# Audio tower: normalised convolution, decayed linear attention, expert-choice feed-forward

A Trainium2 kernel in raw Bass, and a series of changes to it. Each change is traced through the code, then its result is given.

Every engine walks the same list `ORDER` once per iteration and does its own share of each stage: `A` for a new batch, `S`, `T` and `V` (attention) for the batch before it, and `C` for the batch two behind. The tensor engine forms convolutions, window sums, projections and attention products in one-bank PSUM tensors such as `pa`, `ps`, `po` and `pst`, and the vector engine, among others, reads them back. Stage `T` builds eleven running states per batch in `state`, and stage `V` combines two of them, or one for the first chunk, with the masked scores `P` for each of six chunks. A second loop then sends the selected rows through the experts and adds the weighted results into the output rows by indirect DMA. All ordering between engines is by semaphores; most of the first loop's thresholds come from `b.count(per, k, back)`, which computes them from the batch number.

## The inputs

The reference program's inputs, by name, type and shape:

~~~text
x: float32 [16, 750, 64]
L0_tok_kernel: float32 [9, 64, 128]
L0_tok_bias: float32 [128]
L0_attn_Wqkv: float32 [128, 384]
L0_attn_bqkv: float32 [384]
L0_attn_Wout: float32 [128, 128]
L0_attn_bout: float32 [128]
L0_attn_ln_gamma: float32 [128]
L0_attn_ln_beta: float32 [128]
L0_attn_decay_logits: float32 [8]
L0_ffn_W_router: float32 [128, 32]
L0_ffn_b_router: float32 [32]
L0_ffn_W_up: float32 [8, 128, 341]
L0_ffn_b_up: float32 [8, 341]
L0_ffn_W_down: float32 [32, 341, 128]
L0_ffn_b_down: float32 [32, 128]
~~~

## The kernel

This version passes the check below. Parts that the changes do not touch are left out, as marked.

~~~python
import concourse.bass as bass
from concourse import mybir
from contextlib import ExitStack
def audio_tower_kernel(nc, x_cols, x_rows, tok_w, tok_b, w_qkv, b_qkv, w_out, b_out, ln_g, ln_b, decay,
                       w_router, b_router, w_up, b_up, w_down, b_down, out):
    f32, bf16, f16 = mybir.dt.float32, mybir.dt.bfloat16, mybir.dt.float16
    i32, u16 = mybir.dt.int32, mybir.dt.uint16
    ALU, ACT, AX = mybir.AluOpType, mybir.ActivationFunctionType, mybir.AxisListType
    TAPS, CIN, D = tok_w.shape
    NB = x_cols.shape[0] - 1
    XW = x_cols.shape[2]
    C, NC = x_rows.shape[1], x_rows.shape[2]
    LP = NC * C
    LO = XTOKENS - TAPS + 1
    REAL = LO - (NC - 1) * C
    H = decay.shape[0]
    E = D // H
    E1 = E + 1
    N = NB * LO
    NP = NB * LP
    NJ = NB * NC
    NE = w_router.shape[1]
    NG = w_up.shape[0]
    GS = NE // NG
    F = w_up.shape[2]
    CAP = N // NE
    FC = 114
    SL = 128
    SLOT0, GOT, PUT = (0, 128, 254), (128, 128, 117), (128, 126, 117)
    SLOTS = SLOT0[2] + SL
    ROW = D + NE
    SEG = 128 // NE
    KEYS = NP // SEG
    DVE_KEYS = 1476
    ACT_HALF = SEG * (KEYS - DVE_KEYS) / 2
    NH = NC // 2
    HALF = [(0, NH), (NH, NC)]
    HC = C // 2
    QH = LP // 2
    SG = 3
    TK = 2 * NC - 1
    WIN = NH * D
    LAM = 1.0 / (1.0 + 1e-07)
    EPS_W, EPS_LN, EPS_DEN = 1e-07, 1e-05, 1e-05
    assert GS == 4 and C == 128 and NC == 2 * SG and XW >= LP + TAPS - 2 and CAP * NE == N
    assert 3 * FC == F + 1 and sum(PUT) == CAP and 0 < REAL <= C
    ctx = ExitStack()
    with ctx:
        ctx.enter_context(nc.allow_low_precision(reason="the search's counts are whole numbers up to 2048, exact in float16"))
        def sb(name, shape, dt=f32):
            return ctx.enter_context(nc.sbuf_tensor(name, shape, dt))
        def pb(name):
            return ctx.enter_context(nc.psum_tensor(name, [128, 512], f32))
        def sem(name):
            return ctx.enter_context(nc.semaphore(name))
        rows = nc.dram_tensor("token_rows", (NP, ROW), f32, kind="Internal").ap()
# ... lines 57 to 69 left out
        lam_row = sb("lam_row", [128, H])
        steps = sb("steps", [128, SG + 1, H])
        powers = sb("powers", [128, SG + 1, H])
        esteps = sb("esteps", [HC, SG, 2, H])
        epst = sb("epst", [HC, SG, 2, H])
        lam_diag = sb("lam_diag", [128, H, E])
        lam_seg = sb("lam_seg", [128, 1])
        blk = sb("blk", [128, H * E1])
        causal = sb("causal", [C, HC])
        expo = sb("expo", [128, 3, NC])
        padneg = sb("padneg", [C, 1])
        xT = sb("xT", [128, 2, XW])
        xr = sb("xr", [C, 2, NC, CIN])
        sq = sb("sq", [C, NC, CIN])
        tsum = sb("tsum", [C, NC + 1])
        wnorm = sb("wnorm", [C, 4, NC])
        y = sb("y", [C, NC, D])
        hres = sb("hres", [C, NC, D])
        st1 = sb("st1", [C, NC, 6])
# ... lines 89 to 93 left out
        tqk = sb("tqk", [128, 2, LP])
        eqk = sb("eqk", [128, 2, LP])
        f = sb("f", [128, 2, 2, 2, QH])
        qb = sb("qb", [128, 2, 2, 4, QH])
        kd = sb("kd", [128, 2, 2, NC, 2, HC])
        kt = sb("kt", [C, 2, NC, D])
        sv = sb("sv", [C, 2, NC, H, E1])
        vm = sb("vm", [C, 2, NC, 2, H * E1])
        P = sb("P", [C, 2, 2, 4, HC])
        state = sb("state", [128, 2 * NC, H * E1])
        den = sb("den", [HC, 2, 2 * H])
        o = sb("o", [HC, 2, NC, 2 * D])
        oT = sb("oT", [128, LP])
        z = sb("z", [C, NC, D])
        zsq = sb("zsq", [C, NC, D])
        ss2 = sb("ss2", [C, NC])
        ve2 = sb("ve2", [C, NC])
        rs2 = sb("rs2", [C, NC])
        hb = sb("hb", [C, 2, NC, D])
# ... lines 113 to 183 left out
        S = {n: sem(n) for n in names}
# ... lines 185 to 195 left out
            def __init__(self, m, par):
                self.m, self.par = m, par
            def count(self, per, k, back=0):
                return self.m * (2 * per) + (per * (self.par - back) + k)
            def index(self):
                return self.m * 2 + self.par
        def BEFORE(b):
            return Batch(b.m, 0) if b.par else Batch(b.m - 1, 1)
        def AFTER(b):
            return Batch(b.m + 1, 0) if b.par else Batch(b.m, 1)
        def need(eng, s, value):
            if isinstance(value, int) and value <= 0:
                return
            eng.wait_ge(S[s] if isinstance(s, str) else s, value)
        def chunks(half):
            return range(*HALF[half])
        def hold(eng, s, value):
            if isinstance(value, int) and value <= 0:
                return
            eng.wait_ge(S[s] if isinstance(s, str) else s, value)
            eng.sem_inc(S["held_sync" if eng is nc.sync else "held_pool" if eng is nc.gpsimd else "held_act"])
        ORDER = [("A", "ts"), ("C", "o0"), ("A", "conv0"), ("T", 0), ("S", 0), ("A", "sq"), ("A", "win"), ("T", 1),
                 ("C", "w0"), ("A", "w"), ("T", 2), ("A", "x"), ("C", "o1"), ("C", "z0"), ("T", 3), ("C", "out"),
                 ("A", "scale"), ("S", 1), ("A", "h0"), ("C", "zq0"), ("A", "rl0"), ("A", "dq"), ("C", "w1"),
                 ("C", "z1"), ("C", "s0"), ("T", 4), ("A", "conv1"), ("A", "st0"), ("C", "zq1"), ("A", "dk"),
                 ("T", 5), ("C", "s1"), ("A", "h1"), ("V", 0), ("S", 2), ("A", "st1"), ("V", 1), ("C", "zg0"),
                 ("S", 3), ("A", "hn0"), ("A", "hn1"), ("C", "zg1"), ("A", "rl1"), ("T", 6), ("V", 2), ("A", "dv"),
                 ("A", "hnT0"), ("A", "hnT1"), ("S", 4), ("A", "q0"), ("T", 7), ("C", "h20"), ("A", "q1"),
                 ("C", "h21"), ("C", "st0"), ("C", "st1"), ("T", 8), ("A", "k0"), ("A", "fq0"), ("V", 3),
                 ("A", "k1"), ("A", "fq1"), ("A", "fk0"), ("T", 9), ("C", "hn0"), ("A", "fk1"), ("S", 5),
                 ("A", "v0"), ("A", "v1"), ("C", "hn1"), ("V", 4), ("C", "t0"), ("T", 10), ("C", "max"),
                 ("A", "vs"), ("C", "t1"), ("A", "kt0"), ("C", "rows"), ("A", "hb"), ("C", "ex"), ("C", "r0"),
                 ("C", "r1"), ("A", "kt1"), ("V", 5), ("C", "soft")]
        PEEL_IN, TAIL = 4, 2
        QK = ("q0", "q1", "k0", "k1")
        assert ORDER.index(("C", "h21")) < ORDER.index(("A", "hb"))
        def run(eng, part):
            def iteration(M, p, a, b, c):
                before = Batch(M, 0) if p else Batch(M - 1, 1)
                batch = {"A": Batch(M, p), "S": before, "T": before, "V": before, "C": Batch(M - 1, p)}
                for stage, what in ORDER:
                    if {"A": a, "S": b, "T": b, "V": b, "C": c}[stage]:
                        part(stage, what, batch[stage])
# ... lines 239 to 245 left out
        SEG_BANKS = [pa[0], pa[1], ps[0], ps[1], po, pst]
        GROUPS, GC = len(SEG_BANKS), KEYS // len(SEG_BANKS)
        EARLY = KEYS - GC
        assert GC == 4 * C and (GROUPS - 1) * 4 * SEG <= (NB - 1) * NC
        class Expert:
            def __init__(self, m, k):
                self.m, self.k = m + k // 4, k % 4
                self.par = k % 2
            def count(self, per, k, back=0):
                return self.m * (4 * per) + (per * (self.k - back) + k)
            def half(self, back=0):
                return self.m * 2 + (self.k // 2 + 1 - back)
            def index(self):
                return self.m * 4 + self.k
# ... lines 260 to 262 left out
        UP, DOWN = ("up0", "up1", "up2"), ("down0", "down1", "down2")
        BEHIND = {"I": 0, "F": 2, "D": 3}
        def run2(eng, part):
            def iteration(M, p, on):
                for stage, what in ORDER2:
                    k = p - BEHIND[stage]
                    if on[stage]:
                        part(stage, what, Expert(M, k) if k >= 0 else Expert(M - 1, k + 4))
            for i in range(4):
                iteration(0, i, {stage: i >= back for stage, back in BEHIND.items()})
            with eng.Fori(1, NE // 4) as M:
                for p in range(4):
                    iteration(M, p, {stage: True for stage in BEHIND})
            for i in range(max(BEHIND.values())):
                iteration(NE // 4, i, {stage: i < back for stage, back in BEHIND.items()})
        def last(b):
            return isinstance(b.m, int) and b.index() == NB - 1
        def first(b):
            return isinstance(b.m, int) and b.index() == 0
# ... lines 282 to 285 left out
            def load_x(b):
                eng.dma_start(xr[:, b.par, :, :], x_rows[b.index(), :, :, :]).then_inc(xr_in[b.par], 16)
                eng.dma_start(xT[:, b.par, :], x_cols[b.index(), :, :]).then_inc(x_in[b.par], 16)
# ... lines 289 to 304 left out
            def store_rows(b):
                hold(eng, "hn2_done", b.count(2, 2))
                hold(eng, "probs_row", b.count(1, 1))
                eng.dma_start(rows[bass.ds(b.index() * LP, LP), :].rearrange("(c p) d -> p c d", p=C),
                              row[:, b.par, :, :]).then_inc(row_out[b.par], 16)
# ... lines 310 to 368 left out
        def _(eng):
            made = [0]
            def step(ins):
                made[0] += 1
                ins.then_inc(S["consts_pool"], 1)
                eng.wait_ge(S["consts_pool"], made[0])
            step(eng.memset(band[:, :, :], 1.0))
            step(eng.affine_select(out=band[:, 0, :], in_=band[:, 0, :], compare_op=ALU.is_ge, fill=0.0, base=0,
                                   pattern=[[-1, C]], channel_multiplier=1))
            step(eng.affine_select(out=band[:, 0, :], in_=band[:, 0, :], compare_op=ALU.is_ge, fill=0.0, base=TAPS - 1,
                                   pattern=[[1, C]], channel_multiplier=-1))
            step(eng.affine_select(out=band[:, 1, :], in_=band[:, 1, :], compare_op=ALU.is_ge, fill=0.0, base=TAPS - 1 - C,
                                   pattern=[[1, C]], channel_multiplier=-1))
            eng.memset(expo[:, 0, :], -0.5).then_inc(S["consts_pool"], 1)
            eng.memset(expo[:, 1, :], 0.5).then_inc(S["consts_pool"], 1)
            eng.memset(expo[:, 2, :], EPS_LN).then_inc(S["consts_pool"], 1)
            made[0] += 3
            step(eng.memset(ident[:, :], 0.0))
            step(eng.affine_select(out=ident[:, :], in_=ident[:, :], compare_op=ALU.not_equal, fill=1.0, base=0,
                                   pattern=[[-1, 128]], channel_multiplier=1))
            assert made[0] == FIRST_CONSTS
            step(eng.iota(steps[:, 0:SG, :], pattern=[[-C, SG], [0, H]], base=0, channel_multiplier=-1,
                          allow_small_or_imprecise_dtypes=True))
            step(eng.memset(steps[:, SG, :], float(SG * C)))
            step(eng.iota(esteps[:, :, :, :], pattern=[[-C, SG], [-HC, 2], [0, H]], base=0, channel_multiplier=-1,
                          allow_small_or_imprecise_dtypes=True))
# ... lines 395 to 401 left out
            eng.memset(vm[:, :, :, :, :], 0.0).then_inc(S["zero_done"], 1)
            eng.memset(causal[:, :], 1.0).then_inc(S["consts_pool"], 1)
            eng.memset(padneg[:, :], 0.0).then_inc(S["consts_pool"], 1)
            made[0] += 2
            step(eng.memset(blk[:, :], 1.0))
# ... lines 407 to 418 left out
            def late_constants():
                step(eng.memset(same_expert[:, :], 0.0))
                for k in range(-3, 4):
                    step(eng.affine_select(out=same_expert[:, :], in_=same_expert[:, :], compare_op=ALU.not_equal,
                                           fill=1.0, base=NE * k, pattern=[[-1, 128]], channel_multiplier=1))
                eng.memset(onesb[:, :], 1.0).then_inc(S["consts_pool"], 1)
                eng.memset(chunkb[:, :], float(C)).then_inc(S["consts_pool"], 1)
                eng.memset(mask[:, :], 0.0).then_inc(S["consts_pool"], 1)
                eng.memset(target[:, :], float(CAP) - ACT_HALF).then_inc(S["consts_pool"], 1)
                eng.tensor_scalar(half_expert[:, :], same_expert[:, :], -0.5, None, ALU.mult).then_inc(S["consts_pool"], 1)
                made[0] += 5
                for m in (above, upto, before):
# ... lines 431 to 442 left out
            def part(stage, what, b):
                if (stage, what) == ("A", "w"):
                    need(eng, "wsum_sb", b.count(1, 1))
                    need(eng, "scale_step", b.count(3, 1, back=1))
                    eng.tensor_tensor(wnorm[:, 1, :], wnorm[:, 0, :], expo[:, 1, :], ALU.pow).then_inc(S["wnorm_done"], 1)
                if (stage, what) == ("A", "st1"):
                    need(eng, "ve1_done", b.count(1, 1))
                    need(eng, "hn_done", b.count(2, 2, back=1))
                    eng.tensor_tensor(rs1[:, :], ve1[:, :], expo[:, 0, :], ALU.pow).then_inc(S["rs1_done"], 1)
                if (stage, what) == ("C", "o0") and first(b):
                    late_constants()
                if (stage, what) == ("C", "s1"):
                    need(eng, "zs_done", b.count(2, 2))
                    need(eng, "zg_done", b.count(2, 2, back=1))
                    eng.tensor_tensor(ve2[:, :], ss2[:, :], expo[:, 2, :], ALU.add).then_inc(S["ve2_done"], 1)
                    need(eng, "ve2_done", b.count(1, 1))
                    eng.tensor_tensor(rs2[:, :], ve2[:, :], expo[:, 0, :], ALU.pow).then_inc(S["rs2_done"], 1)
                if (stage, what) == ("C", "st1"):
                    need(eng, "ve3_done", b.count(1, 1))
                    need(eng, "hn2_done", b.count(2, 2, back=1))
                    eng.tensor_tensor(rs3[:, :], ve3[:, :], expo[:, 0, :], ALU.pow).then_inc(S["rs3_done"], 1)
                    need(eng, "rs3_done", b.count(1, 1))
                    eng.tensor_tensor(mr3[:, :], mv3[:, :], rs3[:, :], ALU.mult).then_inc(S["mr3_done"], 1)
            run(eng, part)
            eng.wait_ge(S["keys_done"], 3)
# ... lines 468 to 472 left out
            def part2(stage, what, e):
# ... lines 474 to 483 left out
                if (stage, what) == ("D", "out"):
                    hold(eng, "yw_done", e.count(2, 2))
                    hold(eng, y_out, e.count(48, 0))
                    for t in range(3):
                        n = PUT[t]
                        eng.indirect_dma_start(
                            out=out_rows, out_offset=bass.IndirectOffsetOnAxis(ap=idx[0:n, e.k, t:t + 1], axis=0),
                            in_=yw[0:n, e.par, t, :], in_offset=None, compute_op=ALU.add).then_inc(y_out, 16)
            run2(eng, part2)
        @block.scalar
        def _(eng):
            eng.wait_ge(S["decay_in"], 16)
            eng.activation(lam_row[:, :], lam_row_in[:, :], ACT.Exp, scale=-1.0).then_inc(S["lam_exp"], 1)
            def part(stage, what, b):
                if (stage, what) == ("C", "z0") and last(b):
# ... lines 499 to 588 left out
            def count_signs(keys, nbits, steps_before, counts_before):
                with eng.Fori(0, nbits // 2) as r:
                    for k in range(2):
                        hold(eng, "bit_step", r * 6 + (steps_before + 2 + 3 * k))
                        eng.activation(signs, keys[:, DVE_KEYS:], ACT.Sign, scale=-1.0, bias=cand[:, :],
                                       accum_out=sign_sum[:, :]).then_inc(S["signs_done"], 1)
# ... lines 595 to 622 left out
        def _(eng):
            eng.wait_ge(S["consts_pool"], FIRST_CONSTS)
            def turn(n):
                eng.wait_ge(S["probs_done"], 2 * NB if n == GROUPS - 1 else 2 * (NB - 1))
                eng.wait_ge(S["consts_pool"], N_CONSTS)
                for k in range(4):
                    j = 4 * (4 * n + k)
                    mm = eng.transpose(SEG_BANKS[n][:, k * C:(k + 1) * C],
                                       probs[:, j:j + 4, :].rearrange("p j e -> p (j e)"), ident[:, :])
                mm.then_inc(S["seg_ps"], 1)
            def part(stage, what, b):
                if (stage, what) == ("C", "z0") and last(b):
                    for n in range(GROUPS - 1):
                        turn(n)
                if (stage, what) == ("A", "win"):
                    need(eng, "tsum_done", b.count(1, 1))
                    need(eng, "kt_sb", b.count(2, 2, back=1))
                    eng.matmul(pa[1][:, WIN:WIN + NC], band[:, 0, :], tsum[:, 0:NC], start=True, stop=False, skip_group_check=True)
                    eng.matmul(pa[1][:, WIN:WIN + NC], band[:, 1, :], tsum[:, 1:NC + 1], start=False, stop=True,
                               skip_group_check=True).then_inc(S["wsum_ps"], 1)
                if (stage, what) in (("A", "conv0"), ("A", "conv1")):
                    half = int(what[4])
                    if first(b):
                        eng.wait_ge(S["wc_in"], 16 * 3)
                    need(eng, x_in[b.par], b.m * 16 + 16)
                    need(eng, "kt_sb", b.count(2, half + 1, back=1))
                    if half:
                        need(eng, "wsum_sb", b.count(1, 1))
                    for c in chunks(half):
                        k = c - HALF[half][0]
                        dst = pa[half][:, k * D:(k + 1) * D]
                        for t in range(4):
                            a = c * C + 2 * t
                            eng.matmul(dst, xT[:, b.par, a:a + C], wc[:, t, :], start=(t == 0), stop=False)
                        a = c * C + TAPS - 2
                        mm = eng.matmul(dst, xT[CIN:128, b.par, a:a + C], wc[CIN:128, 4, :], start=False, stop=True)
                    mm.then_inc(S["conv_ps"], 1)
                if stage == "A" and what in ("hnT0", "hnT1"):
                    half = int(what[-1])
                    if first(b) and half == 0:
                        eng.wait_ge(S["weights_in"], 16 * N_WEIGHTS)
                        eng.wait_ge(S["center_done"], 1)
                        eng.matmul(po[:, 0:3 * D], cen[:, :], wraw[:, :], start=True, stop=True,
                                   skip_group_check=True).then_inc(S["wqkv_ps"], 1)
                    need(eng, "hn_done", b.count(2, half + 1))
                    need(eng, "tanh_done", b.count(NC, HALF[half][1]))
                    for c in chunks(half):
                        k = c - HALF[half][0]
                        mm = eng.transpose(pa[half][:, k * C:(k + 1) * C], hn[:, c, :], ident[:, :])
                    mm.then_inc(S["hnt_ps"], 1)
                if stage == "A" and what in QK:
                    n = QK.index(what)
# ... lines 675 to 711 left out
                if stage == "T":
                    k = what
                    c, u = k // 2, k % 2
                    own = slice(HC * u, HC * u + HC)
                    if k == 0:
                        need(eng, "kt_sb", b.count(2, 2))
                        need(eng, "vs_done", b.count(1, 1))
                    need(eng, "state_done", b.count(TK, k))
                    if k == 2 * SG:
                        eng.matmul(pst[:, 0:H * E1], ident[:, :], state[:, k, :], start=True, stop=False,
                                   skip_group_check=True)
                    eng.matmul(pst[:, 0:H * E1], kt[own, b.par, c, :], sv[own, b.par, c, :, :].rearrange("p h e -> p (h e)"),
                               start=(k == 0), stop=True, skip_group_check=True).then_inc(S["st_ps"], 1)
                if stage == "V":
                    c = what
                    if c == 0:
                        need(eng, vm_in[b.par], b.m * 32 + 32)
                        if first(b):
                            eng.wait_ge(S["wqkv_sb"], 1)
                    need(eng, "o_done", b.count(NC, c))
                    need(eng, "state_done", b.count(TK, 2 * c + 1))
                    for u in range(2):
                        if 2 * c + u:
                            eng.matmul(po[0:HC, u * H * E1:(u + 1) * H * E1], f[:, b.par, 0, u, c * HC:(c + 1) * HC],
                                       state[:, 2 * c + u, :], start=(u == 0 or c == 0), stop=False,
                                       skip_group_check=True)
                    need(eng, "p_done", b.count(NC, c + 1))
                    values = vm[:, b.par, c, :, :].rearrange("p u (g j e) -> p (u g) j e", g=2, j=4)
                    outs = po[0:HC, 0:2 * H * E1].rearrange("p (a j e) -> p a j e", a=4, j=4)
                    for pack, pair in enumerate((slice(0, 4, 3), slice(1, 3))):
                        for j in range(4):
                            mm = eng.matmul(outs[:, pair, j, :], P[:, c % 2, pack, j, :], values[:, pair, j, :],
                                            start=False, stop=(pack == 1 and j == 3), skip_group_check=True)
                    mm.then_inc(S["o_ps"], 1)
                if stage == "C" and what in ("o0", "o1"):
                    half = int(what[-1])
# ... lines 748 to 786 left out
            def sum_hits(value):
                need(eng, "hits_done", value)
                eng.matmul(pst[:, 0:1], same_expert[:, :], hits[:, 0:1], start=True, stop=False)
                need(eng, "signs_done", value)
                eng.matmul(pst[:, 0:1], half_expert[:, :], sign_sum[:, :], start=False, stop=True).then_inc(S["hits_ps"], 1)
# ... lines 792 to 864 left out
        def _(eng):
            eng.memset(qb[:, :, :, :, :], 0.0).then_inc(S["zero_done"], 1)
            eng.memset(tsum[:, NC:NC + 1], 0.0).then_inc(S["decays_done"], 1)
            eng.wait_ge(S["lam_exp"], 1)
            eng.tensor_scalar(lam_row[:, :], lam_row[:, :], 1.0, None, ALU.add).then_inc(S["lam_done"], 1)
            eng.wait_ge(S["lam_done"], 1)
            eng.reciprocal(lam_row[:, :], lam_row[:, :]).then_inc(S["lam_done"], 1)
            def spread_rates():
                eng.wait_ge(S["consts_pool"], FIRST_CONSTS)
                eng.tensor_scalar(cen[:, :], ident[:, :], 1.0 / D, None, ALU.subtract).then_inc(S["center_done"], 1)
                eng.wait_ge(S["powers_done"], 2)
                ones = sv[:, :, :, :, E:E1].rearrange("p a (g s) h e -> p (a g) (s h) e", g=2)
                for k in range(4):
                    eng.tensor_copy(ones[:, k], powers[:, 0:SG, :].rearrange("p s h -> p (s h)").unsqueeze(2)
                                    ).then_inc(S["decays_done"], 1)
                eng.tensor_scalar(epst[:, :, :, :], epst[:, :, :, :], EPS_DEN * float(E) ** 0.5, None, ALU.mult
                                  ).then_inc(S["decays_done"], 1)
                eng.tensor_tensor(lam_diag[:, :, :], ident[:, :].rearrange("p (h e) -> p h e", h=H),
                                  powers[:, SG, :].unsqueeze(2).to_broadcast([128, H, E]), ALU.mult
                                  ).then_inc(S["decays_done"], 1)
                eng.wait_ge(S["decays_done"], 7)
                eng.tensor_reduce(lam_seg[:, :], lam_diag[:, :, :].rearrange("p h e -> p (h e)"), AX.X, ALU.add
                                  ).then_inc(S["decays_done"], 1)
            def center_out():
                eng.wait_ge(S["weights_in"], 16 * N_WEIGHTS)
                eng.tensor_reduce(wmean[:, 0:1], wo[:, :], AX.X, ALU.add).then_inc(S["decays_done"], 1)
                eng.tensor_reduce(wmean[:, 1:2], rowb[:, 2, :], AX.X, ALU.add).then_inc(S["decays_done"], 1)
                eng.wait_ge(S["decays_done"], 10)
                eng.tensor_scalar(wmean[:, :], wmean[:, :], 1.0 / D, None, ALU.mult).then_inc(S["decays_done"], 1)
                eng.wait_ge(S["decays_done"], 11)
                eng.tensor_scalar(wo[:, :], wo[:, :], wmean[:, 0:1], None, ALU.subtract).then_inc(S["center_done"], 1)
                eng.tensor_scalar(rowb[:, 2, :], rowb[:, 2, :], wmean[:, 1:2], None, ALU.subtract).then_inc(S["center_done"], 1)
            def part(stage, what, b):
                if (stage, what) == ("A", "ts"):
                    need(eng, "sq_done", b.count(1, 1))
                    need(eng, "wsum_ps", b.count(1, 1, back=1))
                    eng.tensor_reduce(tsum[:, 0:NC], sq[:, :, :], AX.X, ALU.add).then_inc(S["tsum_done"], 1)
                if (stage, what) == ("A", "w"):
                    need(eng, "wsum_ps", b.count(1, 1))
                    need(eng, "wnorm_done", b.count(1, 1, back=1))
                    eng.tensor_scalar(wnorm[:, 0, :], pa[1][:, WIN:WIN + NC], 0.0, None, ALU.max).then_inc(S["wsum_sb"], 1)
                    if first(b):
                        spread_rates()
                if (stage, what) == ("A", "scale"):
                    need(eng, "wnorm_done", b.count(1, 1))
                    eng.tensor_scalar(wnorm[:, 2, :], wnorm[:, 1, :], EPS_W, None, ALU.add).then_inc(S["scale_step"], 1)
                    need(eng, "scale_step", b.count(3, 1))
                    eng.reciprocal(wnorm[:, 2, :], wnorm[:, 2, :]).then_inc(S["scale_step"], 1)
                    need(eng, "scale_step", b.count(3, 2))
                    need(eng, "tanh_done", b.count(NC, NC, back=1))
                    eng.tensor_scalar(wnorm[:, 3, :], wnorm[:, 2, :], 1.0, LAM, ALU.min, ALU.mult).then_inc(S["scale_step"], 1)
                    if first(b):
                        center_out()
                if (stage, what) in (("A", "h0"), ("A", "h1")):
# ... lines 919 to 921 left out
                    eng.tensor_tensor(y[:, lo:hi, :], y[:, lo:hi, :], rowb[:, 0:1, :].to_broadcast([C, hi - lo, D]),
                                      ALU.add).then_inc(S["ybias_done"], 1)
                if (stage, what) == ("A", "hb"):
                    need(eng, "ybias_done", b.count(2, 2))
# ... lines 926 to 928 left out
                if (stage, what) in (("A", "st0"), ("A", "st1")):
                    half = int(what[2])
                    need(eng, "h_done", b.count(2, half + 1))
                    for c in chunks(half):
                        eng.bn_stats(st1[:, c, :], hres[:, c, :]).then_inc(S["stats1"], 1)
                    if half:
                        base = NC + 3
                        need(eng, "stats1", b.count(base, NC))
                        need(eng, "rs1_done", b.count(1, 1, back=1))
                        eng.tensor_tensor(tmp1[:, 0, :], st1[:, :, 1], st1[:, :, 4], ALU.subtract).then_inc(S["stats1"], 1)
                        eng.scalar_tensor_tensor(out=tmp1[:, 1, :], in0=st1[:, :, 2], scalar=D * EPS_LN, in1=st1[:, :, 5],
                                                 op0=ALU.add, op1=ALU.add).then_inc(S["stats1"], 1)
                        need(eng, "stats1", b.count(base, NC + 1))
                        eng.scalar_tensor_tensor(out=tmp1[:, 2, :], in0=tmp1[:, 0, :], scalar=0.25, in1=tmp1[:, 0, :],
                                                 op0=ALU.mult, op1=ALU.mult).then_inc(S["stats1"], 1)
                        need(eng, "stats1", b.count(base, NC + 3))
                        eng.scalar_tensor_tensor(out=ve1[:, :], in0=tmp1[:, 1, :], scalar=1.0 / D, in1=tmp1[:, 2, :],
# ... lines 946 to 953 left out
                if stage == "A" and what in ("fq0", "fq1", "fk0", "fk1"):
# ... lines 955 to 961 left out
                    eng.scalar_tensor_tensor(out=f[:, b.par, w, u, :], in0=eqk[:, w, cols], scalar=1.0, in1=tqk[:, w, cols],
                                             op0=ALU.min, op1=ALU.add).then_inc(S["f_done"], 1)
                if stage == "A" and what in ("v0", "v1"):
                    half = int(what[-1])
# ... lines 966 to 969 left out
                    eng.tensor_tensor(sv[:, b.par, lo:hi, :, 0:E],
                                      pa[half][:, 0:(hi - lo) * D].rearrange("p (c h e) -> p c h e", h=H, e=E),
                                      rowb[:, 1:2, :].to_broadcast([C, hi - lo, D]).rearrange("p c (h e) -> p c h e", h=H),
                                      ALU.add).then_inc(S["v_sb"], 1)
                if (stage, what) == ("A", "vs"):
                    need(eng, "v_sb", b.count(2, 2))
# ... lines 976 to 980 left out
                if stage == "S":
                    c = what
                    if c == 0 and first(b):
                        eng.wait_ge(S["consts_pool"], ATTENTION_CONSTS)
                    need(eng, "s_ps", b.count(NC, c + 1))
                    need(eng, "o_ps", b.count(NC, c - 1))
                    eng.tensor_tensor(P[:, c % 2, :, :, :].rearrange("p k j t -> p (k j) t"),
                                      ps[c % 2][:, 0:H * HC].rearrange("p (h t) -> p h t", h=H),
                                      causal[:, :].unsqueeze(1).to_broadcast([C, H, HC]), ALU.mult).then_inc(S["p_done"], 1)
                if stage == "T":
                    k = what + 1
                    if k == 1 and first(b):
                        eng.wait_ge(S["consts_pool"], ATTENTION_CONSTS)
                        eng.wait_ge(S["decays_done"], 8)
                    need(eng, "st_ps", b.count(TK, k))
                    need(eng, "o_ps", b.count(NC, k // 2 + 1, back=1))
                    if k == 2 * SG:
                        eng.scalar_tensor_tensor(out=state[:, k, :], in0=pst[:, 0:H * E1], scalar=lam_seg[:, 0:1],
                                                 in1=blk[:, :], op0=ALU.mult, op1=ALU.mult).then_inc(S["state_done"], 1)
                    else:
                        eng.tensor_tensor(state[:, k, :], pst[:, 0:H * E1], blk[:, :], ALU.mult
                                          ).then_inc(S["state_done"], 1)
                if stage == "V":
                    c = what
                    need(eng, "o_ps", b.count(NC, c + 1))
                    if c == 0:
                        need(eng, "ot_ps", b.count(2, 2, back=2))
                    ov = po[0:HC, 0:2 * H * E1].rearrange("p (a e) -> p a e", a=2 * H)
                    need(eng, "o_done", b.count(NC, c))
                    eng.tensor_tensor(den[:, 0, :], ov[:, :, E], epst[:, c % SG, :, :].rearrange("p u h -> p (u h)"), ALU.add
# ... lines 1011 to 1014 left out
                    eng.tensor_tensor(o[:, b.par, c, :].rearrange("p (a e) -> p a e", a=2 * H), ov[:, :, 0:E],
                                      den[:, 1, :].unsqueeze(2).to_broadcast([HC, 2 * H, E]), ALU.mult).then_inc(S["o_done"], 1)
                if (stage, what) in (("C", "z0"), ("C", "z1")):
                    half = int(what[1])
# ... lines 1019 to 1021 left out
                    eng.tensor_tensor(z[:, lo:hi, :], pc[half][:, 0:(hi - lo) * D].rearrange("p (c d) -> p c d", d=D),
                                      rowb[:, 2:3, :].to_broadcast([C, hi - lo, D]), ALU.add).then_inc(S["z_done"], 1)
                if (stage, what) in (("C", "s0"), ("C", "s1")):
                    half = int(what[1])
                    lo, hi = HALF[half]
                    need(eng, "zsq_done", b.count(2, half + 1))
                    need(eng, "rs2_done", b.count(1, 1, back=1))
                    eng.tensor_reduce(ss2[:, lo:hi], zsq[:, lo:hi, :], AX.X, ALU.add).then_inc(S["zs_done"], 1)
                if (stage, what) in (("C", "zg0"), ("C", "zg1")):
                    half = int(what[2])
# ... lines 1032 to 1104 left out
                        def after(n):
                            return r * 6 + (steps_before + 2 + 3 * k + n)
# ... lines 1107 to 1146 left out
            def part2(stage, what, e):
# ... lines 1148 to 1177 left out
                if (stage, what) == ("I", "idx"):
# ... lines 1179 to 1184 left out
                    eng.scalar_tensor_tensor(out=idx[:, e.k, :], in0=p_small[0:SL, 4:7], scalar=-float(C), in1=wrap[:, :],
                                             op0=ALU.add, op1=ALU.subtract).then_inc(S["idx_done"], 1)
                if (stage, what) == ("D", "out"):
                    need(eng, "dn_ps", e.count(1, 1))
                    need(eng, y_out, e.count(48, 48, back=2))
                    need(eng, "gcol_done", e.count(2, 2))
                    n = PUT[2]
                    eng.tensor_tensor(yw[:, e.par, 0:2, :], p_dn[0:SL, 0:2 * D].rearrange("p (t d) -> p t d", t=2),
                                      gcol[:, e.par, 0:2].unsqueeze(2).to_broadcast([SL, 2, D]), ALU.mult
                                      ).then_inc(S["yw_done"], 1)
                    eng.tensor_scalar(yw[0:n, e.par, 2, :], p_dn[0:n, 2 * D:3 * D], gcol[0:n, e.par, 2:3], None, ALU.mult
                                      ).then_inc(S["yw_done"], 1)
            run2(eng, part2)
N_WEIGHTS = 11
HIGH_BITS, LOW_BITS = 14, 16
FIRST_CONSTS, ATTENTION_CONSTS, N_CONSTS = 9, 20, 41
_INS = ['x_cols', 'x_rows', 'L0_tok_kernel', 'L0_tok_bias', 'L0_attn_Wqkv', 'L0_attn_bqkv', 'L0_attn_Wout', 'L0_attn_bout',
        'L0_attn_ln_gamma', 'L0_attn_ln_beta', 'L0_attn_decay_logits', 'L0_ffn_W_router', 'L0_ffn_b_router',
        'L0_ffn_W_up', 'L0_ffn_b_up', 'L0_ffn_W_down', 'L0_ffn_b_down']
XTOKENS, CHUNK, CHUNKS, TAPS = 750, 128, 6, 9
_OUTS = [((16, CHUNK * CHUNKS, 128), 'float32')]
def laid_out(np, x):
    nb, tokens, cin = x.shape
    cols = np.zeros((nb + 1, 2, cin, CHUNK * CHUNKS + TAPS - 1), x.dtype)
    rows = np.zeros((nb + 1, CHUNKS * CHUNK, cin), x.dtype)
    for t in range(2):
        cols[:nb, t, :, :tokens - t] = x[:, t:, :].transpose(0, 2, 1)
    rows[:nb, :tokens] = x
    rows = rows.reshape(nb + 1, CHUNKS, CHUNK, cin).transpose(0, 2, 1, 3)
    return {"x_cols": cols.reshape(nb + 1, 2 * cin, cols.shape[3]), "x_rows": np.ascontiguousarray(rows)}
def kernel(**inputs):
# ... lines 1216 to 1222 left out
    for name in _INS:
        a = _np.ascontiguousarray(inputs[name])
        arrays[f"in_{name}_dram"] = a
        args.append(nc.dram_tensor(f"in_{name}_dram", a.shape, _mybir.dt.from_np(a.dtype), kind="ExternalInput").ap())
    for i, (shape, dtype) in enumerate(_OUTS):
        dt = _mybir.dt.from_np(_np.dtype(dtype))
        args.append(nc.dram_tensor(f"out_{i}_dram", shape, dt, kind="ExternalOutput").ap())
# ... lines 1230 to 1233 left out
~~~

## The check

Each version is built for the chip and then run in the instruction-level simulator with its race detector on. The run must end, and the outputs must be finite and agree with the reference within bounds. A version can fail by a data race (a PSUM bank conflict among them), a semaphore race, a deadlock, NaN or inf, wrong values, a read of memory that it has not written, or a refusal by the build. The simulator fills memory that was never written with NaN and refuses most reads of bytes that still belong to an earlier tile.

## Change 1, to the kernel above

This one passes the check and is taken as given; some later changes start from it.

~~~diff
--- before.py
+++ after.py
@@ -39,6 +39,7 @@
     QH = LP // 2
     SG = 3
     TK = 2 * NC - 1
+    RING = 4
     WIN = NH * D
     LAM = 1.0 / (1.0 + 1e-07)
     EPS_W, EPS_LN, EPS_DEN = 1e-07, 1e-05, 1e-05
@@ -100,7 +101,7 @@
         sv = sb("sv", [C, 2, NC, H, E1])
         vm = sb("vm", [C, 2, NC, 2, H * E1])
         P = sb("P", [C, 2, 2, 4, HC])
-        state = sb("state", [128, 2 * NC, H * E1])
+        state = sb("state", [128, RING, H * E1])
         den = sb("den", [HC, 2, 2 * H])
         o = sb("o", [HC, 2, NC, 2 * D])
         oT = sb("oT", [128, LP])
@@ -214,18 +215,18 @@
                 return
             eng.wait_ge(S[s] if isinstance(s, str) else s, value)
             eng.sem_inc(S["held_sync" if eng is nc.sync else "held_pool" if eng is nc.gpsimd else "held_act"])
-        ORDER = [("A", "ts"), ("C", "o0"), ("A", "conv0"), ("T", 0), ("S", 0), ("A", "sq"), ("A", "win"), ("T", 1),
-                 ("C", "w0"), ("A", "w"), ("T", 2), ("A", "x"), ("C", "o1"), ("C", "z0"), ("T", 3), ("C", "out"),
-                 ("A", "scale"), ("S", 1), ("A", "h0"), ("C", "zq0"), ("A", "rl0"), ("A", "dq"), ("C", "w1"),
-                 ("C", "z1"), ("C", "s0"), ("T", 4), ("A", "conv1"), ("A", "st0"), ("C", "zq1"), ("A", "dk"),
-                 ("T", 5), ("C", "s1"), ("A", "h1"), ("V", 0), ("S", 2), ("A", "st1"), ("V", 1), ("C", "zg0"),
-                 ("S", 3), ("A", "hn0"), ("A", "hn1"), ("C", "zg1"), ("A", "rl1"), ("T", 6), ("V", 2), ("A", "dv"),
-                 ("A", "hnT0"), ("A", "hnT1"), ("S", 4), ("A", "q0"), ("T", 7), ("C", "h20"), ("A", "q1"),
-                 ("C", "h21"), ("C", "st0"), ("C", "st1"), ("T", 8), ("A", "k0"), ("A", "fq0"), ("V", 3),
-                 ("A", "k1"), ("A", "fq1"), ("A", "fk0"), ("T", 9), ("C", "hn0"), ("A", "fk1"), ("S", 5),
-                 ("A", "v0"), ("A", "v1"), ("C", "hn1"), ("V", 4), ("C", "t0"), ("T", 10), ("C", "max"),
-                 ("A", "vs"), ("C", "t1"), ("A", "kt0"), ("C", "rows"), ("A", "hb"), ("C", "ex"), ("C", "r0"),
-                 ("C", "r1"), ("A", "kt1"), ("V", 5), ("C", "soft")]
+        ORDER = [("C", "o0"), ("A", "x"), ("A", "sq"), ("S", 0), ("T", 0), ("C", "o1"), ("T", 1), ("S", 1),
+                 ("A", "ts"), ("C", "w0"), ("C", "w1"), ("V", 0), ("T", 2), ("A", "win"), ("A", "w"), ("C", "z0"),
+                 ("C", "z1"), ("C", "zq0"), ("C", "zq1"), ("A", "conv0"), ("T", 3), ("S", 2), ("C", "s0"),
+                 ("C", "s1"), ("A", "scale"), ("V", 1), ("A", "h0"), ("A", "conv1"), ("T", 4), ("T", 5),
+                 ("C", "zg0"), ("C", "h20"), ("C", "zg1"), ("C", "h21"), ("A", "rl0"), ("A", "h1"), ("A", "st0"),
+                 ("S", 3), ("V", 2), ("T", 6), ("A", "rl1"), ("A", "st1"), ("C", "st0"), ("C", "st1"), ("C", "out"),
+                 ("T", 7), ("S", 4), ("V", 3), ("A", "hn0"), ("A", "hn1"), ("A", "hnT0"), ("A", "hnT1"), ("T", 8),
+                 ("C", "hn0"), ("C", "hn1"), ("A", "q0"), ("A", "q1"), ("A", "fq0"), ("A", "fq1"), ("A", "dq"),
+                 ("A", "k0"), ("A", "k1"), ("T", 9), ("A", "fk0"), ("A", "fk1"), ("A", "dk"), ("S", 5), ("V", 4),
+                 ("A", "v0"), ("A", "v1"), ("A", "vs"), ("A", "dv"), ("T", 10), ("A", "kt0"), ("A", "kt1"),
+                 ("C", "t0"), ("C", "t1"), ("V", 5), ("C", "r0"), ("C", "r1"), ("C", "max"), ("C", "ex"),
+                 ("C", "soft"), ("A", "hb"), ("C", "rows")]
         PEEL_IN, TAIL = 4, 2
         QK = ("q0", "q1", "k0", "k1")
         assert ORDER.index(("C", "h21")) < ORDER.index(("A", "hb"))
@@ -662,6 +663,7 @@
                     if first(b) and half == 0:
                         eng.wait_ge(S["weights_in"], 16 * N_WEIGHTS)
                         eng.wait_ge(S["center_done"], 1)
+                        eng.wait_ge(S["wsum_sb"], 1)
                         eng.matmul(po[:, 0:3 * D], cen[:, :], wraw[:, :], start=True, stop=True,
                                    skip_group_check=True).then_inc(S["wqkv_ps"], 1)
                     need(eng, "hn_done", b.count(2, half + 1))
@@ -718,7 +720,7 @@
                         need(eng, "vs_done", b.count(1, 1))
                     need(eng, "state_done", b.count(TK, k))
                     if k == 2 * SG:
-                        eng.matmul(pst[:, 0:H * E1], ident[:, :], state[:, k, :], start=True, stop=False,
+                        eng.matmul(pst[:, 0:H * E1], ident[:, :], state[:, k % RING, :], start=True, stop=False,
                                    skip_group_check=True)
                     eng.matmul(pst[:, 0:H * E1], kt[own, b.par, c, :], sv[own, b.par, c, :, :].rearrange("p h e -> p (h e)"),
                                start=(k == 0), stop=True, skip_group_check=True).then_inc(S["st_ps"], 1)
@@ -733,7 +735,7 @@
                     for u in range(2):
                         if 2 * c + u:
                             eng.matmul(po[0:HC, u * H * E1:(u + 1) * H * E1], f[:, b.par, 0, u, c * HC:(c + 1) * HC],
-                                       state[:, 2 * c + u, :], start=(u == 0 or c == 0), stop=False,
+                                       state[:, (2 * c + u) % RING, :], start=(u == 0 or c == 0), stop=False,
                                        skip_group_check=True)
                     need(eng, "p_done", b.count(NC, c + 1))
                     values = vm[:, b.par, c, :, :].rearrange("p u (g j e) -> p (u g) j e", g=2, j=4)
@@ -993,12 +995,13 @@
                         eng.wait_ge(S["consts_pool"], ATTENTION_CONSTS)
                         eng.wait_ge(S["decays_done"], 8)
                     need(eng, "st_ps", b.count(TK, k))
-                    need(eng, "o_ps", b.count(NC, k // 2 + 1, back=1))
+                    before = k - RING
+                    need(eng, "o_ps", b.count(NC, before // 2 + 1) if before > 0 else b.count(NC, NC, back=1))
                     if k == 2 * SG:
-                        eng.scalar_tensor_tensor(out=state[:, k, :], in0=pst[:, 0:H * E1], scalar=lam_seg[:, 0:1],
+                        eng.scalar_tensor_tensor(out=state[:, k % RING, :], in0=pst[:, 0:H * E1], scalar=lam_seg[:, 0:1],
                                                  in1=blk[:, :], op0=ALU.mult, op1=ALU.mult).then_inc(S["state_done"], 1)
                     else:
-                        eng.tensor_tensor(state[:, k, :], pst[:, 0:H * E1], blk[:, :], ALU.mult
+                        eng.tensor_tensor(state[:, k % RING, :], pst[:, 0:H * E1], blk[:, :], ALU.mult
                                           ).then_inc(S["state_done"], 1)
                 if stage == "V":
                     c = what
~~~

## Change 2, on top of change 1

This one passes the check and is taken as given; a later change starts from it.

~~~diff
--- before.py
+++ after.py
@@ -455,7 +455,7 @@
                 if (stage, what) == ("C", "s1"):
                     need(eng, "zs_done", b.count(2, 2))
                     need(eng, "zg_done", b.count(2, 2, back=1))
-                    eng.tensor_tensor(ve2[:, :], ss2[:, :], expo[:, 2, :], ALU.add).then_inc(S["ve2_done"], 1)
+                    eng.tensor_scalar(ve2[:, :], ss2[:, :], EPS_LN, None, ALU.add).then_inc(S["ve2_done"], 1)
                     need(eng, "ve2_done", b.count(1, 1))
                     eng.tensor_tensor(rs2[:, :], ve2[:, :], expo[:, 0, :], ALU.pow).then_inc(S["rs2_done"], 1)
                 if (stage, what) == ("C", "st1"):
@@ -663,7 +663,6 @@
                     if first(b) and half == 0:
                         eng.wait_ge(S["weights_in"], 16 * N_WEIGHTS)
                         eng.wait_ge(S["center_done"], 1)
-                        eng.wait_ge(S["wsum_sb"], 1)
                         eng.matmul(po[:, 0:3 * D], cen[:, :], wraw[:, :], start=True, stop=True,
                                    skip_group_check=True).then_inc(S["wqkv_ps"], 1)
                     need(eng, "hn_done", b.count(2, half + 1))
~~~

## Change 3, on top of change 2

~~~diff
--- before.py
+++ after.py
@@ -40,7 +40,7 @@
     SG = 3
     TK = 2 * NC - 1
     RING = 4
-    WIN = NH * D
+    WIN = 2 * H * E1 + 16
     LAM = 1.0 / (1.0 + 1e-07)
     EPS_W, EPS_LN, EPS_DEN = 1e-07, 1e-05, 1e-05
     assert GS == 4 and C == 128 and NC == 2 * SG and XW >= LP + TAPS - 2 and CAP * NE == N
@@ -77,7 +77,7 @@
         lam_seg = sb("lam_seg", [128, 1])
         blk = sb("blk", [128, H * E1])
         causal = sb("causal", [C, HC])
-        expo = sb("expo", [128, 3, NC])
+        expo = sb("expo", [128, 2, NC])
         padneg = sb("padneg", [C, 1])
         xT = sb("xT", [128, 2, XW])
         xr = sb("xr", [C, 2, NC, CIN])
@@ -382,8 +382,7 @@
                                    pattern=[[1, C]], channel_multiplier=-1))
             eng.memset(expo[:, 0, :], -0.5).then_inc(S["consts_pool"], 1)
             eng.memset(expo[:, 1, :], 0.5).then_inc(S["consts_pool"], 1)
-            eng.memset(expo[:, 2, :], EPS_LN).then_inc(S["consts_pool"], 1)
-            made[0] += 3
+            made[0] += 2
             step(eng.memset(ident[:, :], 0.0))
             step(eng.affine_select(out=ident[:, :], in_=ident[:, :], compare_op=ALU.not_equal, fill=1.0, base=0,
                                    pattern=[[-1, 128]], channel_multiplier=1))
@@ -637,9 +636,9 @@
                         turn(n)
                 if (stage, what) == ("A", "win"):
                     need(eng, "tsum_done", b.count(1, 1))
-                    need(eng, "kt_sb", b.count(2, 2, back=1))
-                    eng.matmul(pa[1][:, WIN:WIN + NC], band[:, 0, :], tsum[:, 0:NC], start=True, stop=False, skip_group_check=True)
-                    eng.matmul(pa[1][:, WIN:WIN + NC], band[:, 1, :], tsum[:, 1:NC + 1], start=False, stop=True,
+                    need(eng, "wsum_sb", b.count(1, 1, back=1))
+                    eng.matmul(po[:, WIN:WIN + NC], band[:, 0, :], tsum[:, 0:NC], start=True, stop=False, skip_group_check=True)
+                    eng.matmul(po[:, WIN:WIN + NC], band[:, 1, :], tsum[:, 1:NC + 1], start=False, stop=True,
                                skip_group_check=True).then_inc(S["wsum_ps"], 1)
                 if (stage, what) in (("A", "conv0"), ("A", "conv1")):
                     half = int(what[4])
@@ -647,8 +646,6 @@
                         eng.wait_ge(S["wc_in"], 16 * 3)
                     need(eng, x_in[b.par], b.m * 16 + 16)
                     need(eng, "kt_sb", b.count(2, half + 1, back=1))
-                    if half:
-                        need(eng, "wsum_sb", b.count(1, 1))
                     for c in chunks(half):
                         k = c - HALF[half][0]
                         dst = pa[half][:, k * D:(k + 1) * D]
@@ -663,6 +660,7 @@
                     if first(b) and half == 0:
                         eng.wait_ge(S["weights_in"], 16 * N_WEIGHTS)
                         eng.wait_ge(S["center_done"], 1)
+                        eng.wait_ge(S["wsum_sb"], 1)
                         eng.matmul(po[:, 0:3 * D], cen[:, :], wraw[:, :], start=True, stop=True,
                                    skip_group_check=True).then_inc(S["wqkv_ps"], 1)
                     need(eng, "hn_done", b.count(2, half + 1))
@@ -903,7 +901,7 @@
                 if (stage, what) == ("A", "w"):
                     need(eng, "wsum_ps", b.count(1, 1))
                     need(eng, "wnorm_done", b.count(1, 1, back=1))
-                    eng.tensor_scalar(wnorm[:, 0, :], pa[1][:, WIN:WIN + NC], 0.0, None, ALU.max).then_inc(S["wsum_sb"], 1)
+                    eng.tensor_scalar(wnorm[:, 0, :], po[:, WIN:WIN + NC], 0.0, None, ALU.max).then_inc(S["wsum_sb"], 1)
                     if first(b):
                         spread_rates()
                 if (stage, what) == ("A", "scale"):
@@ -1199,7 +1197,7 @@
             run2(eng, part2)
 N_WEIGHTS = 11
 HIGH_BITS, LOW_BITS = 14, 16
-FIRST_CONSTS, ATTENTION_CONSTS, N_CONSTS = 9, 20, 41
+FIRST_CONSTS, ATTENTION_CONSTS, N_CONSTS = 8, 19, 40
 _INS = ['x_cols', 'x_rows', 'L0_tok_kernel', 'L0_tok_bias', 'L0_attn_Wqkv', 'L0_attn_bqkv', 'L0_attn_Wout', 'L0_attn_bout',
         'L0_attn_ln_gamma', 'L0_attn_ln_beta', 'L0_attn_decay_logits', 'L0_ffn_W_router', 'L0_ffn_b_router',
         'L0_ffn_W_up', 'L0_ffn_b_up', 'L0_ffn_W_down', 'L0_ffn_b_down']
~~~

The change moves the window sums from `pa[1]` to `po` at a new `WIN`, changes the waits around them, and drops the third `expo` row with its count in the constants. Two things are to be checked: whether the `win` matmuls and the read in `w` stay clear of stage `V`'s accumulation and reads in `po`, and whether each `consts_pool` threshold covers the constants its waiter uses.

`P` has 2 * 4 heads, so H is 8, E1 is 17 and `WIN` is 288. Stage `V` uses `po[0:64, 0:272]`, and `win` now writes `po[:, 288:294]` on 128 partitions. The columns differ, but the bank and its first two quadrants are shared. `ORDER` lists V 0, T 2, `win`, `w`. After V 0 increments `o_ps`, the tensor engine's T 2 waits for `state_done` 2, made by the vector engine's T 1. `win` waits for `tsum_done`, made by `ts`, and for the previous batch's `wsum_sb`. The vector engine does all of these before its V 0, and none is `o_done`.

So while the vector engine, released by `o_ps`, reads `ov[:, :, E]` for `den`, the tensor engine may write the window into that bank. V 1 is open the other way: its waits on `o_done` 1, `state_done` 3 and `p_done` 2 all count work listed before `w`. V 0 comes earlier in the list.

The constants add up: four for `band`, two for `expo`, two for `ident` make 8, and each later threshold drops by the one removed memset. The collision in `po` remains.

Verdict: it fails with a data race.

Result: the version failed with a data race.

~~~text
PsumBankConflict: PSUM bank conflict (core 0): DVE READ(po) and the earlier PE WRITE(po) both use PSUM bank 4, partitions 0-31, and nothing orders them: the earlier instruction is PE instruction #73 and engine DVE is only synchronized with PE instructions through #70. Two engines may not access one 2048-byte PSUM bank within the same 32-partition quadrant at the same time, reads included and whether or not their bytes overlap (here partitions 0-127 on PE and 0-63 on DVE): the bank is one single-ported RAM per partition and the hardware does not arbitrate. On trn2 the NEFF runs to completion and NRT reports TRAINIUM_NC_ERROR_TYPE_PSUM_COLLISION (NRT_EXEC_COMPLETED_WITH_ERR, code 1004), a colliding read can return corrupted data and a colliding Activation or DVE write is mostly dropped; measured for every pairing of a PE write, an Activation read or write and a DVE read or write in one block, clean across quadrants and across banks. Order the two with a semaphore wait, or put them on different banks. (neuron-cc's scheduler fences such pairs, in a pass concourse does not run; Tile serializes the accesses to each PSUM bank.)
[cut]
~~~

## Change 4, to the kernel above

~~~diff
--- before.py
+++ after.py
@@ -39,7 +39,8 @@
     QH = LP // 2
     SG = 3
     TK = 2 * NC - 1
-    WIN = NH * D
+    RING = 4
+    WIN = 2 * H * E1 + 16
     LAM = 1.0 / (1.0 + 1e-07)
     EPS_W, EPS_LN, EPS_DEN = 1e-07, 1e-05, 1e-05
     assert GS == 4 and C == 128 and NC == 2 * SG and XW >= LP + TAPS - 2 and CAP * NE == N
@@ -902,7 +903,7 @@
                 if (stage, what) == ("A", "w"):
                     need(eng, "wsum_ps", b.count(1, 1))
                     need(eng, "wnorm_done", b.count(1, 1, back=1))
-                    eng.tensor_scalar(wnorm[:, 0, :], pa[1][:, WIN:WIN + NC], 0.0, None, ALU.max).then_inc(S["wsum_sb"], 1)
+                    eng.tensor_scalar(wnorm[:, 0, :], po[:, WIN:WIN + NC], 0.0, None, ALU.max).then_inc(S["wsum_sb"], 1)
                     if first(b):
                         spread_rates()
                 if (stage, what) == ("A", "scale"):
@@ -993,12 +994,13 @@
                         eng.wait_ge(S["consts_pool"], ATTENTION_CONSTS)
                         eng.wait_ge(S["decays_done"], 8)
                     need(eng, "st_ps", b.count(TK, k))
-                    need(eng, "o_ps", b.count(NC, k // 2 + 1, back=1))
+                    before = k - RING
+                    need(eng, "o_ps", b.count(NC, before // 2 + 1) if before > 0 else b.count(NC, NC, back=1))
                     if k == 2 * SG:
-                        eng.scalar_tensor_tensor(out=state[:, k, :], in0=pst[:, 0:H * E1], scalar=lam_seg[:, 0:1],
+                        eng.scalar_tensor_tensor(out=state[:, k % RING, :], in0=pst[:, 0:H * E1], scalar=lam_seg[:, 0:1],
                                                  in1=blk[:, :], op0=ALU.mult, op1=ALU.mult).then_inc(S["state_done"], 1)
                     else:
-                        eng.tensor_tensor(state[:, k, :], pst[:, 0:H * E1], blk[:, :], ALU.mult
+                        eng.tensor_tensor(state[:, k % RING, :], pst[:, 0:H * E1], blk[:, :], ALU.mult
                                           ).then_inc(S["state_done"], 1)
                 if stage == "V":
                     c = what
~~~

The change sets a new `WIN`, makes `w` read the window from `po`, and makes stage `T` write `state` at `k % RING` under a new `o_ps` wait. Two things are to be checked: whether the columns `w` reads are those the `win` matmuls write, and whether stage `T`'s writes land in the slots the matmuls read, with an `o_ps` wait that `ORDER` can satisfy.

`P` has 2 * 4 heads, so H is 8, E1 is 17 and `WIN` becomes 288. The `win` matmuls still name `pa[1][:, WIN:WIN + NC]` and fill columns 288 to 293 there. `w` waits for their `wsum_ps` and then reads the same columns of `po`. In the first batch the printed writes to `po` all come later: the `cen` matmul stands in `hnT0`, listed after `w`, stage `V` runs one iteration behind `A`, and `turn` starts at the last batch. The first `w` reads `po` before any write. On a chip it would take leftover PSUM contents in place of the window sums.

Stage `T` writes slots 0 to 3, while the matmuls still read `state[:, 2 * c + u, :]` and `state[:, k, :]`, so slots 4 to 11 are named by reads but by no printed write. The wait also closes a circle. At `("T", 4)`, k = 5, the vector engine waits for `o_ps` 1 from V 0. This `ORDER` puts V 0 after T 5, where the tensor engine waits for `state_done` 5, the write just blocked. Both faults belong to attention, an iteration later, so the read in `w` is met first.

Verdict: it reads memory that it has not written, or goes out of bounds.

Result: the version read memory that it had not written, or went out of bounds.

~~~text
RuntimeError: Attempt to read data for psum tensor po (id: 5) accessed memory that's uninitialized
~~~

## Change 5, on top of change 1

~~~diff
--- before.py
+++ after.py
@@ -40,7 +40,7 @@
     SG = 3
     TK = 2 * NC - 1
     RING = 4
-    WIN = NH * D
+    WIN = 2 * H * E1 + 16
     LAM = 1.0 / (1.0 + 1e-07)
     EPS_W, EPS_LN, EPS_DEN = 1e-07, 1e-05, 1e-05
     assert GS == 4 and C == 128 and NC == 2 * SG and XW >= LP + TAPS - 2 and CAP * NE == N
@@ -663,7 +663,6 @@
                     if first(b) and half == 0:
                         eng.wait_ge(S["weights_in"], 16 * N_WEIGHTS)
                         eng.wait_ge(S["center_done"], 1)
-                        eng.wait_ge(S["wsum_sb"], 1)
                         eng.matmul(po[:, 0:3 * D], cen[:, :], wraw[:, :], start=True, stop=True,
                                    skip_group_check=True).then_inc(S["wqkv_ps"], 1)
                     need(eng, "hn_done", b.count(2, half + 1))
~~~

The change moves the window sums to a lower `WIN` within `pa[1]` and removes the `wsum_sb` wait before the first matmul into `po`. Two things are to be checked: whether the window's columns in `pa[1]` hold no other live data from the `win` matmuls until `w` has read them, and whether the first matmul into `po` needs no ordering after that read.

With H = 2 * 4 heads from `P` and E1 = 17, `WIN` becomes 288, and the window is columns 288 to 293 of `pa[1]`. `conv1` writes columns 0 to 383 there, so its third chunk, 256 to 383, now covers the window. Before its matmuls `conv1` keeps `need(eng, "wsum_sb", b.count(1, 1))`, and `w` increments `wsum_sb` on the instruction that reads the window. `win` itself waits for both `kt_sb` counts of the previous batch, the same `kt_sb` count that `conv1` asks for before it refills the tensor. `ORDER` lists `win` and `w` next to each other, and `conv0` writes `pa[0]`. The window is therefore read before any convolution column replaces it, and `conv1` then overwrites it through `start=(t == 0)`.

The `po` matmul reads `cen` and `wraw` behind `center_done` and `weights_in`, and writes another bank than the window's. `conv1` precedes `hnT0` in `ORDER`, so the tensor engine has already waited for `wsum_sb` 1 in the first batch. Dropping the second wait for the same count takes no ordering away.

Verdict: it passes the check.

Result: the version passed the check.
